# A change to a kernel

A Trainium2 kernel in raw Bass. Each change is traced through the code before it is run; then its result is given, and at the end why.

## The inputs

From the reference program:

~~~python
kernel_name = 'mk_flamingo_gated_d1_seqx_r4_5f485a'
~~~

The reference program's inputs, by name, type and shape:

~~~text
x: float32 [4, 512, 1024]
ctx_4096: float32 [4, 64, 1024]
g_xattn: float32 [1]
g_ffn: float32 [1]
L0_xattn_Wq: float32 [4096, 1024]
L0_xattn_Wk: float32 [1024, 1024]
L0_xattn_Wv: float32 [1024, 1024]
L0_xattn_Wd: float32 [1024, 4096]
L0_ffn_w_gate: float32 [512, 1024]
L0_ffn_s_wgate: float32 [512]
L0_ffn_w_up: float32 [512, 1024]
L0_ffn_s_wup: float32 [512]
L0_ffn_w_down: float32 [1024, 512]
L0_ffn_s_wdown: float32 [1024]
L0_ffn_inv_gate: float32 [1024]
L0_ffn_inv_up: float32 [1024]
L0_ffn_inv_inter: float32 [512]
~~~

## The kernel

This version passes the check below. Parts that the changes do not touch are left out, as marked.

~~~python
from contextlib import ExitStack
import numpy as np
import concourse.bass as bass
from concourse import mybir
F32 = mybir.dt.float32
F32R = mybir.dt.float32r
BF16 = mybir.dt.bfloat16
ACT = mybir.ActivationFunctionType
ALU = mybir.AluOpType
AX_X = mybir.AxisListType.X
P = 128
BATCH, SEQ, DIM = 4, 512, 1024
HEADS, KV_HEADS, HD, KEYS = 32, 8, 128, 64
FFN = 512
HALVES = 2
EC = DIM // P
FC = FFN // P
HTOK = BATCH * SEQ // HALVES
HTILES = HTOK // P
TILES = HALVES * HTILES
PTILES = SEQ // P
HKEYS = BATCH * KEYS // HALVES
PAIRS = HEADS // 2
UPP = HTILES // 2
GROUPS = KV_HEADS
UPG = 2 * UPP
UNITS = PAIRS * UPP
# ... lines 28 to 34 stand in the diff
MAGIC = 12582912.0
QMAX = 127.0
# ... lines 37 to 55 left out
def gated_block(nc, x, ctx_t, g_att, g_ffn, wq_t, wk_t, wv_t, wd_t, wg_t, wu_t, wo_t,
                s_gate, s_up, s_down, inv_gate, inv_up, inv_inter, consts, out):
    kv_dram = nc.dram_tensor("kv_scratch", (HALVES * GROUPS, P, 3, HKEYS), F32, kind="Internal").ap()
    x1_dram = nc.dram_tensor("x1_scratch", (TILES, P, DIM), F32, kind="Internal").ap()
    root = ExitStack()
    with root:
        def sem(name):
            return root.enter_context(nc.semaphore(name))
        def sb(stack, name, shape, dt):
            return stack.enter_context(nc.sbuf_tensor(name, [P] + shape, dt))
        cst = sb(root, "cst", [C_ATT], F32)
        eps = sb(root, "eps", [1], F32)
# ... lines 68 to 76 stand in the diff
        psum = root.enter_context(nc.psum_tensor("psum", [P, 8 * CH], F32))
# ... lines 78 to 94 stand in the diff
            with ExitStack() as over:
                xp_a = sb(over, "xp_a", [2, DIM], F32)
            vw_hi = sb(s, "vw_hi", [2, 2, DIM], F32R)
            with ExitStack() as over:
                xp_b = sb(over, "xp_b", [2, DIM], F32)
# ... lines 100 to 110 left out
            wq_st = sb(s, "wq_st", [2, CH], F32)
            wd_st = sb(s, "wd_st", [2, CH], F32)
            rot = sb(s, "rot", [2, CH], F32)
            red = sb(s, "red", [3, 4], F32)
# ... lines 115 to 125 stand in the diff
            uo = sb(s, "uo", [2, FFN], F32)
# ... lines 127 to 134 stand in the diff
            w_st = sb(s, "w_st", [3, EC * CH], F32)
            wg = sb(s, "wg", [EC, FFN], BF16)
            wu = sb(s, "wu", [EC, FFN], BF16)
            wo = sb(s, "wo", [FC, DIM], BF16)
            v_ig = sb(s, "v_ig", [DIM], F32)
            v_iu = sb(s, "v_iu", [DIM], F32)
            v_sd = sb(s, "v_sd", [DIM], F32)
# ... lines 142 to 158 stand in the diff
        wq_hi_done, wq_lo_done = sem("wq_hi_done"), sem("wq_lo_done")
        wd_hi_done, wd_lo_done = sem("wd_hi_done"), sem("wd_lo_done")
        k_in, v_in = sem("k_in"), sem("v_in")
        q_done, rope_mul, rope_done, qt_ps, qt_done = sem("q_done"), sem("rope_mul"), sem("rope_done"), sem("qt_ps"), sem("qt_done")
        s_done, mask_done, max_done, sub_done, exp_done = sem("s_done"), sem("mask_done"), sem("max_done"), sem("sub_done"), sem("exp_done")
        sum_done, rcp_done, p_done = sem("sum_done"), sem("rcp_done"), sem("p_done")
# ... lines 165 to 171 stand in the diff
        xb_in = [sem("xb_in0"), sem("xb_in1")]
        y_done, xg_done, xu_done = sem("y_done"), sem("xg_done"), sem("xu_done")
        amax_done, imax_done = sem("amax_done"), sem("imax_done")
        scale_done, inv_done, rg_done, ru_done = sem("scale_done"), sem("inv_done"), sem("rg_done"), sem("ru_done")
# ... lines 176 to 179 left out
        xi_done, iscale_done, iinv_done, ri_done = sem("xi_done"), sem("iscale_done"), sem("iinv_done"), sem("ri_done")
        ti_ps, qi_done, dn_ps = sem("ti_ps"), sem("qi_done"), sem("dn_ps")
        ogate_done, r_done, sum2_done = sem("ogate_done"), sem("r_done"), sem("sum2_done")
        out_store = [sem("out_store0"), sem("out_store1")]
# ... lines 184 to 195 stand in the diff
            return (xp_a if t < 4 else xp_b)[:, t % 2, :]
        def w_view(t):
            return t[:, :, :].rearrange("p b (c n) -> p b c n", n=256)
# ... lines 199 to 209 stand in the diff
                    sp.wait_ge(kv_hi_done, b - 1)
# ... lines 211 to 229 stand in the diff
                sp.dma_start(wq_st[:, k % 2, :], wq_t[0, :, k * CH:(k + 1) * CH]).then_inc(wq_in[k % 2], 16)
                sp.wait_ge(wd_hi_done, k - 1)
                sp.wait_ge(wd_lo_done, k - 1)
                sp.dma_start(wd_st[:, k % 2, :], wd_t[0, :, k * CH:(k + 1) * CH]).then_inc(wd_in[k % 2], 16)
# ... lines 234 to 253 left out
            for half in range(HALVES):
                with sp.Fori(0, GROUPS) as g:
                    for s in range(UPG):
# ... lines 257 to 261 left out
                            load_w(wd_st, wd_t, wd_hi_done, wd_lo_done, wd_in, pair, 2 * dt - 4, nxt)
                            load_w(wd_st, wd_t, wd_hi_done, wd_lo_done, wd_in, pair, 2 * dt - 3, nxt)
# ... lines 264 to 273 stand in the diff
                    for t in range(2, 6):
                        dst = xp_a if t < 4 else xp_b
                        sp.dma_start(dst[:, t % 2, :], x[HTILES + t, :, :]).then_inc(xl_in[t], 16)
                    for t in range(6, 8):
# ... lines 278 to 284 stand in the diff
            for w in (wq_in, wd_in):
                for k in range(2):
                    sp.wait_ge(w[k], 16 * 2 * (HALVES * PAIRS + 1))
            sp.wait_ge(wq_hi_done, 4 * (HALVES * PAIRS + 1))
# ... lines 289 to 305 stand in the diff
                        sp.wait_ge(y_done, i * 2 + (s + 1))
                        sp.dma_start(xa[:, s % 2, :], x1_dram[(i * 2 + (s + 2)) % TILES, :, :]).then_inc(xa_in[s % 2], 16)
                    if there(s - 2):
                        if there(s - 4):
                            sp.wait_ge(sum2_done, i * 2 + (s - 3))
                        sp.dma_start(xb[:, s % 2, :], x1_dram[i * 2 + (s - 2), :, :]).then_inc(xb_in[s % 2], 16)
# ... lines 312 to 318 stand in the diff
            for k in range(2):
                sp.wait_ge(xa_in[k], 16 * (TILES // 2 + 1))
                sp.wait_ge(out_store[k], 16 * (TILES // 2))
        @block.tensor
        def _(pe):
            def three(dst, a_hi, a_lo, b_hi, b_lo, start, stop):
# ... lines 325 to 334 stand in the diff
                    if m - 2 >= KVB:
                        pe.wait_ge(kv_out_lo, m - 1 - KVB)
                for j in range(2):
                    ins = pe.transpose(bank(2 + m % 2)[:, j * P:(j + 1) * P], kv_a[:, j * P:(j + 1) * P], ident)
                ins.then_inc(kv_tp, 1)
            for b in range(KVB):
                pe.wait_ge(kv_hi_done, b + 1)
                pe.wait_ge(kv_lo_done, b + 1)
# ... lines 343 to 348 stand in the diff
                    ins.then_inc(kv_ps, 1)
                    if m >= 1:
                        kv_turn(m - 1)
            kv_turn(2 * KVB - 1)
            for half in range(HALVES):
                for t in range(HTILES):
# ... lines 355 to 358 left out
                    for ec in range(EC):
                        ins = pe.transpose(bank(6 * (t % 2), 2)[:, ec * P:(ec + 1) * P],
# ... lines 361 to 364 left out
                def run(base, pair0, todo, there):
                    def queries(s, part):
# ... lines 367 to 376 left out
                        for ec in range(e0, e0 + 4):
                            ins = three(dst, xt_hi[:, ec, cols], xt_lo[:, ec, cols], w_view(wq_hi)[:, par, ec, :],
# ... lines 379 to 381 left out
                    def turn_queries(n):
                        pe.wait_ge(rope_done, base + (n + 1))
                        for j in range(4):
                            ins = pe.transpose(bank(T_BANK)[:, j * P:(j + 1) * P], rot[:, 0, j * P:(j + 1) * P], ident)
# ... lines 386 to 462 left out
            def ffn(i, todo, there):
                for s in todo:
# ... lines 465 to 476 left out
                    if there(s - 3):
                        pe.wait_ge(qi_clip, i * 2 + (s - 2))
                        for n in range(2):
                            for c in range(FC):
                                ins = pe.matmul(bank(6 + n), qi[:, (s - 3) % 2, c, :], wo[:, c, n * CH:(n + 1) * CH],
                                                start=(c == 0), stop=(c == FC - 1))
                        ins.then_inc(dn_ps, 1)
                    if there(s - 1):
# ... lines 485 to 487 left out
                        for ec in range(EC):
                            ins = pe.matmul(bank(5), qu[:, 1 - k, ec, :], wu[:, ec, :], start=(ec == 0), stop=(ec == EC - 1))
                        ins.then_inc(u_ps, 1)
                    if there(s):
                        pe.wait_ge(rg_done, i * 2 + (s + 1))
                        for ec in range(EC):
                            ins = pe.transpose(bank(0, 2)[:, ec * P:(ec + 1) * P], xg[:, k, ec * P:(ec + 1) * P], ident)
                        ins.then_inc(tg_ps, 1)
                    if there(s - 2):
# ... lines 497 to 499 left out
                        for c in range(FC):
                            ins = pe.transpose(bank(6)[:, c * P:(c + 1) * P], xi[:, k, c * P:(c + 1) * P], ident)
                        ins.then_inc(ti_ps, 1)
                    if there(s):
                        pe.wait_ge(ru_done, i * 2 + (s + 1))
                        for ec in range(EC):
                            ins = pe.transpose(bank(2, 2)[:, ec * P:(ec + 1) * P], xu[:, k, ec * P:(ec + 1) * P], ident)
                        ins.then_inc(tu_ps, 1)
            ffn(0, range(4), lambda n: n >= 0)
            with pe.Fori(2, TILES // 2) as i:
                ffn(i, range(2), lambda n: True)
# ... lines 511 to 520 stand in the diff
                act.wait_ge(kv_tp, m + 1)
                act.activation(k_all[:, g0:g0 + 2, cols] if m < KVB else v_all[:, 0, g0:g0 + 2, cols],
                               bank(2 + m % 2)[:, 0:KVC].rearrange("p (g k) -> p g k", g=2), ACT.Copy).then_inc(kv_out, 1)
# ... lines 524 to 526 left out
            def split_wd(k, count):
                act.wait_ge(wd_in[k % 2], count * 16)
                act.activation(wd_hi[:, k, :], wd_st[:, k % 2, :], ACT.Copy).then_inc(wd_hi_done, 1)
            for b in range(KVB):
                act.wait_ge(kv_in[b % 2], 16 * (b // 2 + 1))
# ... lines 532 to 556 stand in the diff
                        if n == 0 and hd == 0 and there(s - UPG):
                            act.wait_ge(o_ps, (base + (s - UPP)) * 4)
                        act.wait_ge(vw_ps, (pair0 + s // UPP) * 4 + (2 * n + hd + 1))
                        cols = slice(n * CH, (n + 1) * CH)
                        for bl in range(2):
                            rows = slice(64 * ((hd + bl) % 2), 64 * ((hd + bl) % 2) + 64)
                            act.activation(vw_hi[rows, par, bl, cols], bank(V_BANK + hd)[rows, :], ACT.Copy).then_inc(vw_hi_done, 1)
                    for s in todo:
                        par, dt = (s // UPP) % 2, s % UPP
                        nxt = pair0 + (s // UPP + 1)
                        if there(s) and dt < 2:
                            copy_values(s, 0)
                        if there(s):
                            if dt == 0 and there(s - UPP):
                                act.wait_ge(q_done, base + s)
                            split_wq(1 - par, dt, nxt * 2 + (dt // 2 + 1))
                        if there(s) and dt >= 2:
                            for k in (2 * dt - 4, 2 * dt - 3):
                                act.wait_ge(vw_ps, (pair0 + s // UPP) * 4 + (k + 1))
                                split_wd(k, nxt * 2 + (k // 2 + 1))
                        if there(s - 2):
                            act.wait_ge(pt_ps, base + (s - 1))
                            act.activation(pt_hi[:, s % 2, :, :], p_turned.rearrange("p (t n) -> p t n", t=2), ACT.Copy).then_inc(pt_hi_done, 1)
                        if there(s - 1):
                            act.wait_ge(qt_ps, base + s)
                            act.activation(q_t[:, :, :], bank(T_BANK).rearrange("p (j n) -> p j n", j=4), ACT.Copy).then_inc(qt_done, 1)
                        if there(s - 1):
                            act.wait_ge(sub_done, base + s)
# ... lines 585 to 601 stand in the diff
                               bias=shift2[:, bass.ds(n, 1)]).then_inc(y_done, 1)
            def ffn(i, todo, there):
                for s in todo:
                    k = s % 2
                    if there(s - 1):
                        act.wait_ge(tg_ps, i * 2 + s)
                        act.activation(qg[:, 1 - k, :, :].rearrange("p c n -> p (c n)"), bank(0, 2), ACT.Copy, bias=-MAGIC).then_inc(qg_done, 1)
                    if there(s - 3):
                        act.wait_ge(ti_ps, i * 2 + (s - 2))
                        act.activation(qi[:, (s - 3) % 2, :, :].rearrange("p c n -> p (c n)"), bank(6), ACT.Copy, bias=-MAGIC).then_inc(qi_done, 1)
                    if there(s - 1):
                        act.wait_ge(tu_ps, i * 2 + s)
                        act.activation(qu[:, 1 - k, :, :].rearrange("p c n -> p (c n)"), bank(2, 2), ACT.Copy, bias=-MAGIC).then_inc(qu_done, 1)
                    if there(s + 1):
                        if there(s - 1):
                            act.wait_ge(xu_done, i * 2 + s)
                            act.wait_ge(xg_done, i * 2 + s)
                        rows(i * 2 + (s + 1), 1 - k, i + (s + 1) // 2 + 1)
                    if there(s):
                        act.wait_ge(inv_done, i * 2 + (s + 1))
                        act.activation(xg[:, k, :], xg[:, k, :], ACT.Copy, scale=sc[:, k, 4:5], bias=MAGIC).then_inc(rg_done, 1)
                        act.activation(xu[:, k, :], xu[:, k, :], ACT.Copy, scale=sc[:, k, 5:6], bias=MAGIC).then_inc(ru_done, 1)
                    if there(s - 1):
                        act.wait_ge(go_done, i * 2 + s)
                        act.activation(sl[:, 1 - k, :], go[:, 1 - k, :], ACT.Silu).then_inc(sl_done, 1)
                    if there(s - 2):
                        act.wait_ge(iinv_done, i * 2 + (s - 1))
                        act.activation(xi[:, k, :], xi[:, k, :], ACT.Copy, scale=sc[:, k, 7:8], bias=MAGIC).then_inc(ri_done, 1)
                    if there(s) and s == 1 and not there(-1):
# ... lines 631 to 637 stand in the diff
        @block.gpsimd
# ... lines 639 to 646 stand in the diff
                lower(wq_lo[:, slot, cols], wq_st[:, k % 2, :], wq_hi[:, slot, cols], wq_lo_done)
            def split_wd(k, done):
                pool.wait_ge(wd_hi_done, done)
                lower(wd_lo[:, k, :], wd_st[:, k % 2, :], wd_hi[:, k, :], wd_lo_done)
# ... lines 651 to 653 left out
            for half in range(HALVES):
                def run(base, pair0, todo, there):
                    for s in todo:
                        par, dt = (s // UPP) % 2, s % UPP
                        if there(s - 1):
                            pool.wait_ge(rope_mul, base + s)
                            pool.tensor_tensor(rot[:, 0, :], rot[:, 0, :], rot[:, 1, :], ALU.add).then_inc(rope_done, 1)
                        if there(s):
                            split_wq(1 - par, dt, (pair0 + (s // UPP + 1)) * 4 + (dt + 1))
                        if there(s) and dt >= 2:
                            for k in (2 * dt - 4, 2 * dt - 3):
                                split_wd(k, (pair0 + (s // UPP + 1)) * 4 + (k + 1))
# ... lines 666 to 670 left out
            def ffn(i, todo, there):
                for s in todo:
                    k = s % 2
                    if there(s - 2):
                        pool.wait_ge(uo_done, i * 2 + (s - 1))
                        pool.wait_ge(sl_done, i * 2 + (s - 1))
                        pool.tensor_tensor(go[:, k, :], sl[:, k, :], uo[:, k, :], ALU.mult).then_inc(it_done, 1)
                    if there(s):
                        if there(s - 2):
                            pool.wait_ge(tu_ps, i * 2 + (s - 1))
                        pool.wait_ge(y_done, i * 2 + (s + 1))
                        pool.tensor_tensor(xu[:, k, :], yb[:, k, :], v_iu[:, :], ALU.mult).then_inc(xu_done, 1)
                    if there(s - 2):
                        pool.wait_ge(ib_done, i * 2 + (s - 1))
                        pool.tensor_tensor(xi[:, k, :], ib[:, k, :], v_ii[:, :], ALU.mult).then_inc(xi_done, 1)
                    if there(s - 4):
                        h = s % 2
                        pool.wait_ge(r_done, i * 2 + (s - 3))
                        pool.wait_ge(xb_in[h], (i + (s - 4) // 2) * 16 + 16)
                        pool.tensor_tensor(res[:, h, :], res[:, h, :], xb[:, h, :], ALU.add).then_inc(sum2_done, 1)
            ffn(0, range(4), lambda n: n >= 0)
            with pool.Fori(2, TILES // 2) as i:
                ffn(i, range(2), lambda n: True)
            ffn(0, range(TILES, TILES + 4), lambda n: n < TILES)
        @block.vector
        def _(dve):
# ... lines 697 to 708 stand in the diff
                if m >= KVB:
                    dve.tensor_copy(kv_a[:, :], bank(m % 2)[:, 0:KVC]).then_inc(kv_dve, 1)
                    return
                src, a, b = (v.rearrange("p (g d) -> p g d", g=2) for v in (bank(m % 2)[:, 0:KVC], kv_a[:, :], kv_b[:, :]))
# ... lines 713 to 720 stand in the diff
                g0, cols = 2 * (b % (KVB // 2)), slice(kt * P, (kt + 1) * P)
                dve.wait_ge(kv_out, m + 1)
                lower(v_all[:, 1, g0:g0 + 2, cols], bank(2 + m % 2)[:, 0:KVC].rearrange("p (g k) -> p g k", g=2),
                      v_all[:, 0, g0:g0 + 2, cols], kv_out_lo)
            def statistics(parts, src):
# ... lines 726 to 752 stand in the diff
                    if b >= 2:
                        dve.wait_ge(kv_ps, 2 * (b - 1))
                    lower(kv_lo[:, b % 2, :, :], kv_w[:, b % 2, :, :], kv_hi[:, b % 2, :, :], kv_lo_done)
                for m in (2 * b - 2, 2 * b - 1):
                    if m >= 0:
                        kv_rows(m)
# ... lines 759 to 778 stand in the diff
                    if half == 0:
                        if t >= 2:
                            dve.wait_ge(xt_ps, t - 1)
                        src = acc[:, t, :]
# ... lines 783 to 789 stand in the diff
                for t in range(HTILES):
                    dve.wait_ge(xt_hi_done, half * HTILES + t + 1)
                    lower(xt_lo[:, :, t * P:(t + 1) * P], bank(6 * (t % 2), 2).rearrange("p (c n) -> p c n", c=EC),
                          xt_hi[:, :, t * P:(t + 1) * P], xt_lo_done)
# ... lines 794 to 802 stand in the diff
                        cos = cst[:, C_COS + pt * HD:C_COS + (pt + 2) * HD].rearrange("p (t d) -> p t d", t=2)
                        sin = cst[:, C_SIN + pt * HD:C_SIN + (pt + 2) * HD].rearrange("p (t d) -> p t d", t=2)
                        dve.wait_ge(q_done, base + (n + 1))
# ... lines 806 to 809 left out
                        for a in range(2):
                            d, e = slice(64 * a, 64 * a + 64), slice(64 - 64 * a, 128 - 64 * a)
                            ins = dve.tensor_tensor(to[1][:, :, :, d], src[:, :, :, e],
# ... lines 813 to 835 left out
                    def add(n, c):
                        tile, cols = 2 * (n % UPP) + c // 2, slice((c % 2) * CH, (c % 2 + 1) * CH)
                        dve.wait_ge(o_ps, (base + n) * 4 + (c + 1))
                        src = bank(O_BANK + c % 2)
# ... lines 840 to 842 left out
                    def low_values(s, hd):
                        par, n = (s // UPP) % 2, s % UPP
                        cols = slice(n * CH, (n + 1) * CH)
                        for bl in range(2):
                            rows = slice(64 * ((hd + bl) % 2), 64 * ((hd + bl) % 2) + 64)
# ... lines 848 to 850 left out
                    for s in todo:
                        v = there(s) and s % UPP < 2
                        if there(s - 1):
# ... lines 854 to 859 stand in the diff
                        if there(s - 2):
                            dve.wait_ge(pt_hi_done, base + (s - 1))
                            lower(pt_lo[:, s % 2, :, :], p_turned.rearrange("p (t n) -> p t n", t=2), pt_hi[:, s % 2, :, :], pt_lo_done)
# ... lines 863 to 868 left out
                        if there(s - 2):
# ... lines 870 to 891 stand in the diff
            def greatest(top, src, done):
                dve.tensor_reduce(top, src, AX_X, ALU.max, apply_absolute_value=True).then_inc(done, 1)
            def clip(q, done):
                dve.tensor_scalar(q, q, QMAX, -QMAX, ALU.min, ALU.max).then_inc(done, 1)
            def ffn(i, todo, there):
                for s in todo:
# ... lines 898 to 936 left out
                    if there(s - 3):
# ... lines 938 to 942 left out
                        dve.scalar_tensor_tensor(out=res[:, h, :], in0=bank(6, 2), scalar=gscale[:, h:h + 1], in1=v_sd[:, :],
                                                 op0=ALU.mult, op1=ALU.mult).then_inc(r_done, 1)
                    if there(s - 2):
                        dve.tensor_tensor(gscale[:, k:k + 1], sc[:, k, 6:7], gates[:, 1:2], ALU.mult).then_inc(ogate_done, 1)
                    if there(s - 1):
# ... lines 948 to 954 stand in the diff
def kernel(x, ctx_4096, g_xattn, g_ffn, L0_xattn_Wq, L0_xattn_Wk, L0_xattn_Wv, L0_xattn_Wd, L0_ffn_w_gate, L0_ffn_s_wgate,
# ... lines 956 to 958 left out
    def rows(w, n):
# ... lines 960 to 979 left out
~~~

## The check

Each version is built for the chip and then run in the instruction-level simulator with its race detector on. The run must end, and the outputs must be finite and agree with the reference within bounds. A version can fail by a data race, a semaphore race, a deadlock, NaN or inf, wrong values, a read of memory that it has not written, or a refusal by the build. The simulator fills memory that was never written with NaN and refuses most reads of bytes that still belong to an earlier tile.

## Change 1, to the kernel above

~~~diff
--- before.py
+++ after.py
@@ -28,7 +28,6 @@
 CH = 512
 KVC = 256
 KVB = 2 * DIM // KVC
-SMALL = 3 * KVB + 12
 GAP = 18688 - 17408 - 1024 - 18
 SCALE = float(HD) ** -0.5
 EPS = 1e-5
@@ -68,9 +67,8 @@
         gates = sb(root, "gates", [2], F32)
         stat = sb(root, "stat", [2 * TILES, 6], F32)
         mv = sb(root, "mv", [TILES, 2], F32)
-        newton = sb(root, "newton", [3, TILES], F32)
+        newton = sb(root, "newton", [3, HTILES], F32)
         rstd1 = sb(root, "rstd1", [TILES], F32)
-        mean1 = sb(root, "mean1", [TILES], F32)
         rstd2 = sb(root, "rstd2", [TILES], F32)
         shift2 = sb(root, "shift2", [TILES], F32)
         ident = cst[:, C_ID:C_ID + P]
@@ -78,17 +76,17 @@
         def bank(b, n=1):
             return psum[:, b * CH:(b + n) * CH]
         with ExitStack() as s:
+            k_all = sb(s, "k_all", [GROUPS, BATCH * KEYS], F32)
+            v_all = sb(s, "v_all", [2, GROUPS, BATCH * KEYS], F32R)
             kcst = sb(s, "kcst", [C_ALL - C_ATT], F32)
+            kv_a = sb(s, "kv_a", [KVC], F32)
+            kv_b = sb(s, "kv_b", [KVC], F32)
             ctx = sb(s, "ctx", [EC, BATCH * KEYS], F32)
             ctx_hi = sb(s, "ctx_hi", [EC, BATCH * KEYS], F32R)
             ctx_lo = sb(s, "ctx_lo", [EC, BATCH * KEYS], F32R)
             kv_w = sb(s, "kv_w", [2, EC, KVC], F32)
             kv_hi = sb(s, "kv_hi", [2, EC, KVC], F32R)
             kv_lo = sb(s, "kv_lo", [2, EC, KVC], F32R)
-            kv_a = sb(s, "kv_a", [KVC], F32)
-            kv_b = sb(s, "kv_b", [KVC], F32)
-            k_all = sb(s, "k_all", [GROUPS, BATCH * KEYS], F32)
-            v_all = sb(s, "v_all", [2, GROUPS, BATCH * KEYS], F32R)
         with ExitStack() as s:
             pt_hi = sb(s, "pt_hi", [2, 2, P], F32R)
             pt_lo = sb(s, "pt_lo", [2, 2, P], F32R)
@@ -115,11 +113,8 @@
             xn = sb(s, "xn", [2, DIM], F32)
             acc = sb(s, "acc", [HTILES, DIM], F32)
         with ExitStack() as s:
-            xa = sb(s, "xa", [2, DIM], F32)
             xb = sb(s, "xb", [2, DIM], F32)
-            yb = sb(s, "yb", [2, DIM], BF16)
-            xg = sb(s, "xg", [2, DIM], F32)
-            xu = sb(s, "xu", [2, DIM], F32)
+            res = sb(s, "res", [2, DIM], F32)
             qg = sb(s, "qg", [2, EC, P], BF16)
             qu = sb(s, "qu", [2, EC, P], BF16)
             go = sb(s, "go", [2, FFN], F32)
@@ -127,8 +122,11 @@
             sl = sb(s, "sl", [2, FFN], F32)
             ib = sb(s, "ib", [2, FFN], BF16)
             qi = sb(s, "qi", [2, FC, P], BF16)
-            res = sb(s, "res", [2, DIM], F32)
             xi = sb(s, "xi", [2, FFN], F32)
+            xa = sb(s, "xa", [2, DIM], F32)
+            yb = sb(s, "yb", [2, DIM], BF16)
+            xg = sb(s, "xg", [2, DIM], F32)
+            xu = sb(s, "xu", [2, DIM], F32)
             sc = sb(s, "sc", [2, 8], F32)
             gscale = sb(s, "gscale", [2], F32)
             sb(s, "gap", [GAP], F32)
@@ -142,17 +140,20 @@
             v_ii = sb(s, "v_ii", [FFN], F32)
             v_sg = sb(s, "v_sg", [FFN], F32)
             v_su = sb(s, "v_su", [FFN], F32)
-        cst_in, kcst_in, ctx_in, gate_in = sem("cst_in"), sem("kcst_in"), sem("ctx_in"), sem("gate_in")
+        cst_in, kcst_in, gate_in = sem("cst_in"), sem("kcst_in"), sem("gate_in")
+        ctx_in = [sem("ctx_in0"), sem("ctx_in1")]
         kv_in = [sem("kv_in0"), sem("kv_in1")]
         eps_set, gate_done = sem("eps_set"), sem("gate_done")
-        ctx_hi_done, ctx_lo_done = sem("ctx_hi_done"), sem("ctx_lo_done")
+        ctx_hi_done = sem("ctx_hi_done")
+        ctx_lo_done = [sem("ctx_lo_done0"), sem("ctx_lo_done1")]
         kv_hi_done, kv_lo_done = sem("kv_hi_done"), sem("kv_lo_done")
         kv_ps, kv_dve, kv_tp, kv_out, kv_out_lo = sem("kv_ps"), sem("kv_dve"), sem("kv_tp"), sem("kv_out"), sem("kv_out_lo")
         kv_store = sem("kv_store")
         x_in = [sem(f"x_in{t}") for t in range(HTILES)]
-        xs_in = [sem("xs_in0"), sem("xs_in1")]
+        xs_in = sem("xs_in")
         xl_in = [sem(f"xl_in{t}") for t in range(HTILES)]
         part_done, stat_done, root_done, small_done, xn_done = sem("part_done"), sem("stat_done"), sem("root_done"), sem("small_done"), sem("xn_done")
+        norm2_done = sem("norm2_done")
         xt_ps, xt_hi_done, xt_lo_done = sem("xt_ps"), sem("xt_hi_done"), sem("xt_lo_done")
         wq_in = [sem("wq_in0"), sem("wq_in1")]
         wd_in = [sem("wd_in0"), sem("wd_in1")]
@@ -165,7 +166,7 @@
         pt_ps, pt_hi_done, pt_lo_done = sem("pt_ps"), sem("pt_hi_done"), sem("pt_lo_done")
         vw_ps, vw_hi_done, vw_lo_done = sem("vw_ps"), sem("vw_hi_done"), sem("vw_lo_done")
         o_ps, o_done = sem("o_ps"), sem("o_done")
-        x1_store = sem("x1_store")
+        x1_store = [sem(f"x1_store{t}") for t in range(HTILES)]
         fw_in = [sem("fw_in0"), sem("fw_in1"), sem("fw_in2")]
         fv_in, fw_done, wo_done = sem("fv_in"), sem("fw_done"), sem("wo_done")
         xa_in = [sem("xa_in0"), sem("xa_in1")]
@@ -184,12 +185,6 @@
         Q_BANK, T_BANK, S_BANK, O_BANK, V_BANK = 0, 2, 3, 4, 6
         scores = bank(S_BANK)[:, 0:2 * P]
         p_turned = bank(S_BANK)[:, 2 * P:4 * P]
-        stat_order = []
-        for b in range(KVB + 1):
-            stat_order += [b - 1] * (b >= 1) + [HTILES + b - 3] * (b >= 3)
-        stat_order += [TILES - 2, TILES - 1]
-        def taken(tile):
-            return stat_order.index(tile) + 1
         def rows_of(half, t):
             if half == 0 or t < 2 or t >= 6:
                 return xn[:, t % 2, :]
@@ -199,11 +194,10 @@
         block = root.enter_context(nc.Block())
         @block.sync
         def _(sp):
-            sp.dma_start(ctx[:, :, :], ctx_t).then_inc(ctx_in, 16)
-            def stat_rows(t):
-                if t >= 2:
-                    sp.wait_ge(part_done, taken(HTILES + t - 2))
-                sp.dma_start(xn[:, t % 2, :], x[HTILES + t, :, :]).then_inc(xs_in[t % 2], 16)
+            def load_ctx(c):
+                rows = slice(c * EC // 2, (c + 1) * EC // 2)
+                sp.dma_start(ctx[:, rows, :], ctx_t[:, rows, :]).then_inc(ctx_in[c], 16)
+            load_ctx(0)
             for b in range(KVB):
                 w, n = (wk_t, b) if b < KVB // 2 else (wv_t, b - KVB // 2)
                 if b >= 2:
@@ -211,19 +205,16 @@
                     sp.wait_ge(kv_lo_done, b - 1)
                 sp.dma_start(kv_w[:, b % 2, :, :], w[:, :, n * KVC:(n + 1) * KVC]).then_inc(kv_in[b % 2], 16)
                 if b == 0:
+                    load_ctx(1)
                     sp.dma_start(cst[:, :], consts[:, 0:C_ATT]).then_inc(cst_in, 16)
                     sp.dma_start(kcst[:, :], consts[:, C_ATT:C_ALL]).then_inc(kcst_in, 16)
                 if b == 1:
                     sp.dma_start(gates[:, 0:1], g_att.partition_broadcast(P)).then_inc(gate_in, 16)
                     sp.dma_start(gates[:, 1:2], g_ffn.partition_broadcast(P)).then_inc(gate_in, 16)
                 sp.dma_start(acc[:, b, :], x[b, :, :]).then_inc(x_in[b], 16)
-                if b >= 2:
-                    stat_rows(b - 2)
             for k in range(2):
                 sp.dma_start(wq_st[:, k, :], wq_t[0, :, k * CH:(k + 1) * CH]).then_inc(wq_in[k], 16)
                 sp.dma_start(wd_st[:, k, :], wd_t[0, :, k * CH:(k + 1) * CH]).then_inc(wd_in[k], 16)
-            stat_rows(6)
-            stat_rows(7)
             for k in range(2, 4):
                 sp.wait_ge(wq_hi_done, k - 1)
                 sp.wait_ge(wq_lo_done, k - 1)
@@ -264,10 +255,15 @@
                         if s == 0:
                             sp.wait_ge(vw_ps, g * 8 + (half * GROUPS * 8 + 2))
                             sp.dma_start(k_t[:, :], kv_dram[g + half * GROUPS, :, 0, :]).then_inc(k_in, 16)
+                        if half == 0 and s == 1:
+                            sp.wait_ge(xt_ps, HTILES)
+                            sp.wait_ge(part_done, g + HTILES)
+                            sp.dma_start(xn[:, 0, :], x[g + HTILES, :, :]).then_inc(xs_in, 16)
                         if s == 6:
                             sp.wait_ge(vw_ps, g * 8 + (half * GROUPS * 8 + 8))
                             load_v((g + (half * GROUPS + 1)) % (HALVES * GROUPS))
                 if half == 0:
+                    sp.wait_ge(part_done, TILES)
                     for t in range(2):
                         sp.dma_start(xn[:, t, :], x[HTILES + t, :, :]).then_inc(xl_in[t], 16)
                     sp.wait_ge(o_ps, (UNITS - UPP) * 4)
@@ -278,7 +274,7 @@
                         sp.wait_ge(xt_ps, HTILES + t - 5)
                         sp.dma_start(xn[:, t - 6, :], x[HTILES + t, :, :]).then_inc(xl_in[t], 16)
                     for t in range(HTILES):
-                        sp.wait_ge(x1_store, 16 * HTILES)
+                        sp.wait_ge(x1_store[t], 16)
                         sp.wait_ge(part_done, TILES + t + 1)
                         sp.dma_start(acc[:, t, :], x[HTILES + t, :, :]).then_inc(x_in[t], 16)
             sp.wait_ge(q_done, HALVES * UNITS)
@@ -289,17 +285,14 @@
             sp.wait_ge(wq_lo_done, 4 * (HALVES * PAIRS + 1))
             sp.wait_ge(wd_hi_done, 4 * (HALVES * PAIRS + 1))
             sp.wait_ge(wd_lo_done, 4 * (HALVES * PAIRS + 1))
+            for k in range(2):
+                sp.dma_start(xa[:, k, :], x1_dram[k, :, :]).then_inc(xa_in[k], 16)
             for n, w in enumerate((wg_t, wu_t)):
                 sp.dma_start(w_st[:, n, :], w).then_inc(fw_in[n], 16)
             sp.dma_start(w_st[:, 2, :], wo_t).then_inc(fw_in[2], 16)
             sp.wait_ge(qt_ps, HALVES * UNITS)
             for dst, src in ((v_ig, inv_gate), (v_iu, inv_up), (v_sd, s_down), (v_ii, inv_inter), (v_sg, s_gate), (v_su, s_up)):
                 sp.dma_start(dst[:, :], src.partition_broadcast(P)).then_inc(fv_in, 16)
-            sp.wait_ge(x1_store, TILES * 16)
-            sp.wait_ge(part_done, 2 * TILES)
-            sp.wait_ge(v_in, 32 * (HALVES * GROUPS + 1))
-            for k in range(2):
-                sp.dma_start(xa[:, k, :], x1_dram[k, :, :]).then_inc(xa_in[k], 16)
             def run(i, todo, there):
                 for s in todo:
                     if there(s):
@@ -312,7 +305,11 @@
                     if there(s - 3):
                         sp.wait_ge(sum2_done, i * 2 + (s - 2))
                         sp.dma_start(out[i * 2 + (s - 3), :, :], res[:, (s - 3) % 2, :]).then_inc(out_store[(s - 3) % 2], 16)
+            sp.wait_ge(o_ps, HALVES * UNITS * 4)
+            sp.wait_ge(v_in, 32 * (HALVES * GROUPS + 1))
             run(0, range(4), lambda n: n >= 0)
+            for t in range(HTILES):
+                sp.wait_ge(x1_store[t], 32)
             with sp.Fori(2, TILES // 2) as i:
                 run(i, range(2), lambda n: True)
             run(0, range(TILES, TILES + 3), lambda n: n < TILES)
@@ -325,10 +322,9 @@
                 pe.matmul(dst, a_hi, b_hi, start=start, stop=False)
                 pe.matmul(dst, a_hi, b_lo, start=False, stop=False)
                 return pe.matmul(dst, a_lo, b_hi, start=False, stop=stop)
-            pe.wait_ge(ctx_hi_done, 1)
-            pe.wait_ge(ctx_lo_done, 1)
-            pe.wait_ge(cst_in, 16)
             def kv_turn(m):
+                if m == 0:
+                    pe.wait_ge(cst_in, 16)
                 pe.wait_ge(kv_dve, m + 1)
                 if m >= 2:
                     pe.wait_ge(kv_out, m - 1)
@@ -343,6 +339,9 @@
                 for kt in range(2):
                     m = 2 * b + kt
                     for ec in range(EC):
+                        if m == 0 and ec % (EC // 2) == 0:
+                            pe.wait_ge(ctx_hi_done, 2 * ec // EC + 1)
+                            pe.wait_ge(ctx_lo_done[2 * ec // EC], 1)
                         cols = slice(kt * P, (kt + 1) * P)
                         ins = three(bank(m % 2)[:, 0:KVC], ctx_hi[:, ec, cols], ctx_lo[:, ec, cols],
                                     kv_hi[:, b % 2, ec, :], kv_lo[:, b % 2, ec, :], ec == 0, ec == EC - 1)
@@ -511,10 +510,11 @@
             ffn(0, range(TILES, TILES + 3), lambda n: n < TILES)
         @block.scalar
         def _(act):
-            act.wait_ge(gate_in, 32)
-            act.activation(gates[:, :], gates[:, :], ACT.Tanh).then_inc(gate_done, 1)
-            act.wait_ge(ctx_in, 16)
-            act.activation(ctx_hi[:, :, :], ctx[:, :, :], ACT.Copy).then_inc(ctx_hi_done, 1)
+            def split_ctx(c):
+                rows = slice(c * EC // 2, (c + 1) * EC // 2)
+                act.wait_ge(ctx_in[c], 16)
+                act.activation(ctx_hi[:, rows, :], ctx[:, rows, :], ACT.Copy).then_inc(ctx_hi_done, 1)
+            split_ctx(0)
             def kv_copy(m):
                 b, kt = m // 2, m % 2
                 g0, cols = 2 * (b % (KVB // 2)), slice(kt * P, (kt + 1) * P)
@@ -532,25 +532,30 @@
                 if b >= 2:
                     act.wait_ge(kv_ps, 2 * (b - 1))
                 act.activation(kv_hi[:, b % 2, :, :], kv_w[:, b % 2, :, :], ACT.Copy).then_inc(kv_hi_done, 1)
+                if b == 0:
+                    split_ctx(1)
                 if b >= 2:
                     kv_copy(2 * (b - 2))
                     kv_copy(2 * (b - 2) + 1)
             for m in range(2 * KVB - 4, 2 * KVB):
                 kv_copy(m)
+            act.wait_ge(eps_set, 1)
+            def root(n, half):
+                act.wait_ge(stat_done, HTILES * n)
+                act.activation(newton[:, 0, :], mv[:, half * HTILES:(half + 1) * HTILES, 1], ACT.Sqrt, bias=eps[:, 0:1]).then_inc(root_done, 1)
+            root(1, 0)
             for k in range(4):
                 split_wq(0, k, k // 2 + 1)
                 split_wd(k, k // 2 + 1)
-            act.wait_ge(eps_set, 1)
-            def root(n):
-                act.wait_ge(stat_done, TILES * n)
-                act.activation(newton[:, 0, :], mv[:, :, 1], ACT.Sqrt, bias=eps[:, 0:1]).then_inc(root_done, 1)
-            root(1)
-            act.wait_ge(kv_store, 16 * 6)
+            act.wait_ge(gate_in, 32)
+            act.activation(gates[:, :], gates[:, :], ACT.Tanh).then_inc(gate_done, 1)
             for half in range(HALVES):
                 for t in range(HTILES):
                     act.wait_ge(xt_ps, half * HTILES + t + 1)
                     act.activation(xt_hi[:, :, t * P:(t + 1) * P],
                                    bank(6 * (t % 2), 2).rearrange("p (c n) -> p c n", c=EC), ACT.Copy).then_inc(xt_hi_done, 1)
+                if half == 1:
+                    root(3, 0)
                 def run(base, pair0, todo, there):
                     def copy_values(s, hd):
                         par, n = (s // UPP) % 2, s % UPP
@@ -585,17 +590,22 @@
                             act.activation(prob[:, :, :], prob[:, :, :], ACT.Exp, scale=SCALE).then_inc(exp_done, 1)
                         if there(s) and dt < 2:
                             copy_values(s, 1)
+                        if s >= UNITS:
+                            store_rows(s - UNITS)
+                def store_rows(n):
+                    act.wait_ge(o_done, (half * UNITS + UNITS - UPP + n + 1) * 4)
+                    for t in (2 * n, 2 * n + 1):
+                        act.dma_start(x1_dram[half * HTILES + t, :, :], acc[:, t, :]).then_inc(x1_store[t], 16)
                 run(half * UNITS, half * PAIRS, range(UPG), lambda n: n >= 0)
                 with act.Fori(1, GROUPS) as g:
                     run(g * UPG + half * UNITS, g * 2 + half * PAIRS, range(UPG), lambda n: True)
+                if half == 0:
+                    root(2, 1)
                 run(half * UNITS, half * PAIRS, range(UNITS, UNITS + 3), lambda n: n < UNITS)
-                act.wait_ge(o_done, (half + 1) * UNITS * 4)
-                for t in range(HTILES):
-                    act.dma_start(x1_dram[half * HTILES + t, :, :], acc[:, t, :]).then_inc(x1_store, 16)
-            root(2)
+                store_rows(UPP - 1)
             act.wait_ge(fw_in[0], 16)
             act.activation(wg[:, :, :].rearrange("p c n -> p (c n)"), w_st[:, 0, :], ACT.Copy).then_inc(fw_done, 1)
-            act.wait_ge(small_done, SMALL)
+            act.wait_ge(norm2_done, 1)
             def rows(n, k, at):
                 act.wait_ge(xa_in[k], at * 16)
                 act.activation(yb[:, k, :], xa[:, k, :], ACT.Identity, scale=rstd2[:, bass.ds(n, 1)],
@@ -631,7 +641,10 @@
                         act.wait_ge(fw_in[2], 16)
                         act.activation(wo[:, :, :].rearrange("p c n -> p (c n)"), w_st[:, 2, :], ACT.Copy).then_inc(wo_done, 1)
             rows(0, 0, 1)
-            ffn(0, range(4), lambda n: n >= 0)
+            ffn(0, range(2), lambda n: n >= 0)
+            root(4, 1)
+            ffn(0, range(2, 4), lambda n: n >= 0)
+            act.wait_ge(norm2_done, 2)
             with act.Fori(2, TILES // 2 - 1) as i:
                 ffn(i, range(2), lambda n: True)
             ffn(0, range(TILES - 2, TILES + 3), lambda n: n < TILES)
@@ -639,8 +652,8 @@
         def _(pool):
             def lower(dst, full, hi, done):
                 pool.tensor_tensor(dst, full, hi.bitcast(F32), ALU.subtract).then_inc(done, 1)
-            pool.wait_ge(ctx_hi_done, 1)
-            lower(ctx_lo[:, :, :], ctx[:, :, :], ctx_hi[:, :, :], ctx_lo_done)
+            pool.wait_ge(ctx_hi_done, 2)
+            lower(ctx_lo[:, EC // 2:, :], ctx[:, EC // 2:, :], ctx_hi[:, EC // 2:, :], ctx_lo_done[1])
             def split_wq(slot, k, done):
                 pool.wait_ge(wq_hi_done, done)
                 cols = slice(k * CH, (k + 1) * CH)
@@ -697,12 +710,15 @@
             dve.memset(eps[:, 0:1], EPS).then_inc(eps_set, 1)
             def lower(dst, full, hi, done):
                 dve.tensor_tensor(dst, full, hi.bitcast(F32), ALU.subtract).then_inc(done, 1)
-            dve.wait_ge(kcst_in, 16)
+            dve.wait_ge(ctx_hi_done, 1)
+            lower(ctx_lo[:, 0:EC // 2, :], ctx[:, 0:EC // 2, :], ctx_hi[:, 0:EC // 2, :], ctx_lo_done[0])
             kcos = kcst[:, 0:HD].unsqueeze(1).broadcast_to([P, 2, HD])
             ksin = kcst[:, HD:2 * HD].unsqueeze(1).broadcast_to([P, 2, HD])
-            chain = 0
+            small = 0
             def kv_rows(m):
-                nonlocal chain
+                nonlocal small
+                if m == 0:
+                    dve.wait_ge(kcst_in, 16)
                 dve.wait_ge(kv_ps, m + 1)
                 if m >= 1:
                     dve.wait_ge(kv_tp, m)
@@ -713,8 +729,8 @@
                 dve.tensor_tensor(a, src, kcos, ALU.mult).then_inc(small_done, 1)
                 for d, e in ((slice(0, 64), slice(64, 128)), (slice(64, 128), slice(0, 64))):
                     dve.tensor_tensor(b[:, :, d], src[:, :, e], ksin[:, :, d], ALU.mult).then_inc(small_done, 1)
-                chain += 3
-                dve.wait_ge(small_done, chain)
+                small += 3
+                dve.wait_ge(small_done, small)
                 dve.tensor_tensor(kv_a[:, :], kv_a[:, :], kv_b[:, :], ALU.add).then_inc(kv_dve, 1)
             def kv_low(m):
                 b, kt = m // 2, m % 2
@@ -726,27 +742,30 @@
                 for n in range(2):
                     ins = dve.bn_stats(stat[:, 2 * parts + n, :], src[:, n * CH:(n + 1) * CH])
                 ins.then_inc(part_done, 1)
-            def aggregate(t):
-                dve.bn_aggr(mv[:, t, :], stat[:, 2 * t:2 * t + 2, :]).then_inc(stat_done, 1)
-            def reciprocal_root(n, done, at):
+            def aggregate(half, parts):
+                dve.wait_ge(part_done, parts)
+                for t in range(half * HTILES, (half + 1) * HTILES):
+                    dve.bn_aggr(mv[:, t, :], stat[:, 2 * t:2 * t + 2, :]).then_inc(stat_done, 1)
+            def reciprocal_root(n, half, done):
+                nonlocal small
                 dve.wait_ge(root_done, n)
                 dve.reciprocal(newton[:, 1, :], newton[:, 0, :]).then_inc(small_done, 1)
-                dve.wait_ge(small_done, at + 1)
+                dve.wait_ge(small_done, small + 1)
                 dve.tensor_tensor(newton[:, 2, :], newton[:, 1, :], newton[:, 1, :], ALU.mult).then_inc(small_done, 1)
-                dve.wait_ge(small_done, at + 2)
-                dve.scalar_tensor_tensor(out=newton[:, 2, :], in0=mv[:, :, 1], scalar=eps[:, 0:1], in1=newton[:, 2, :],
-                                         op0=ALU.add, op1=ALU.mult).then_inc(small_done, 1)
-                dve.wait_ge(small_done, at + 3)
+                dve.wait_ge(small_done, small + 2)
+                dve.scalar_tensor_tensor(out=newton[:, 2, :], in0=mv[:, half * HTILES:(half + 1) * HTILES, 1], scalar=eps[:, 0:1],
+                                         in1=newton[:, 2, :], op0=ALU.add, op1=ALU.mult).then_inc(small_done, 1)
+                dve.wait_ge(small_done, small + 3)
                 dve.tensor_scalar(newton[:, 2, :], newton[:, 2, :], -0.5, 1.5, ALU.mult, ALU.add).then_inc(small_done, 1)
-                dve.wait_ge(small_done, at + 4)
-                dve.tensor_tensor(done, newton[:, 1, :], newton[:, 2, :], ALU.mult).then_inc(small_done, 1)
-            def row_statistics(tile):
-                if tile < HTILES:
-                    dve.wait_ge(x_in[tile], 16)
-                    statistics(tile, acc[:, tile, :])
-                else:
-                    dve.wait_ge(xs_in[tile % 2], 16 * ((tile - HTILES) // 2 + 1))
-                    statistics(tile, xn[:, tile % 2, :])
+                dve.wait_ge(small_done, small + 4)
+                dve.tensor_tensor(done[:, half * HTILES:(half + 1) * HTILES], newton[:, 1, :], newton[:, 2, :], ALU.mult).then_inc(small_done, 1)
+                small += 5
+                dve.wait_ge(small_done, small)
+            def second_norm(n, half):
+                reciprocal_root(n, half, rstd2)
+                tiles = slice(half * HTILES, (half + 1) * HTILES)
+                dve.scalar_tensor_tensor(out=shift2[:, tiles], in0=mv[:, tiles, 0], scalar=-1.0, in1=rstd2[:, tiles],
+                                         op0=ALU.mult, op1=ALU.mult).then_inc(norm2_done, 1)
             for b in range(KVB + 1):
                 if b < KVB:
                     dve.wait_ge(kv_hi_done, b + 1)
@@ -759,20 +778,12 @@
                     if m - 2 >= KVB:
                         kv_low(m - 2)
                 if b >= 1:
-                    row_statistics(b - 1)
-                if b >= 3:
-                    row_statistics(HTILES + b - 3)
+                    dve.wait_ge(x_in[b - 1], 16)
+                    statistics(b - 1, acc[:, b - 1, :])
+            aggregate(0, HTILES)
             kv_low(2 * KVB - 2)
             kv_low(2 * KVB - 1)
-            row_statistics(TILES - 2)
-            row_statistics(TILES - 1)
-            dve.wait_ge(part_done, TILES)
-            for t in range(TILES):
-                aggregate(t)
-            dve.wait_ge(stat_done, TILES)
-            dve.tensor_copy(mean1[:, :], mv[:, :, 0]).then_inc(small_done, 1)
-            reciprocal_root(1, rstd1[:, :], 3 * KVB + 1)
-            dve.wait_ge(small_done, 3 * KVB + 6)
+            reciprocal_root(1, 0, rstd1)
             for half in range(HALVES):
                 def normalise(t):
                     tile = half * HTILES + t
@@ -783,7 +794,7 @@
                     else:
                         dve.wait_ge(xl_in[t], 16)
                         src = rows_of(half, t)
-                    dve.tensor_scalar(rows_of(half, t), src, mean1[:, tile:tile + 1], rstd1[:, tile:tile + 1],
+                    dve.tensor_scalar(rows_of(half, t), src, mv[:, tile, 0:1], rstd1[:, tile:tile + 1],
                                       ALU.subtract, ALU.mult).then_inc(xn_done, 1)
                 normalise(0)
                 normalise(1)
@@ -794,9 +805,9 @@
                     if t + 2 < HTILES:
                         normalise(t + 2)
                 if half == 1:
-                    for t in range(HTILES):
-                        statistics(t, acc[:, t, :])
-                def run(base, pair0, todo, there):
+                    aggregate(0, TILES + HTILES)
+                    second_norm(3, 0)
+                def run(base, pair0, todo, there, group):
                     def rope(n):
                         pt = 2 * (n % 2)
                         src = bank(Q_BANK + n % 2).rearrange("p (t h d) -> p t h d", t=2, h=2)
@@ -854,6 +865,9 @@
                             rope(s - 1)
                         if there(s - 2):
                             softmax_b(s - 2)
+                        new_rows = half == 0 and there(s) and s % UPG == 4
+                        if new_rows:
+                            dve.wait_ge(xs_in, group * 16 + 16)
                         if there(s - 3):
                             add(s - 3, 1)
                             add(s - 3, 2)
@@ -870,22 +884,24 @@
                             add(s - 2, 0)
                         if v:
                             low_values(s, 1)
-                run(half * UNITS, half * PAIRS, range(UPG), lambda n: n >= 0)
+                        if new_rows:
+                            for n in range(2):
+                                ins = dve.bn_stats(stat[:, bass.ds(group * 2 + (2 * HTILES + n), 1), :], xn[:, 0, n * CH:(n + 1) * CH])
+                            ins.then_inc(part_done, 1)
+                        if s >= UNITS:
+                            new_statistics(s - UNITS)
+                def new_statistics(n):
+                    dve.wait_ge(o_done, (half * UNITS + UNITS - UPP + n + 1) * 4)
+                    for t in (2 * n, 2 * n + 1):
+                        statistics(half * HTILES + t, acc[:, t, :])
+                run(half * UNITS, half * PAIRS, range(UPG), lambda n: n >= 0, 0)
                 with dve.Fori(1, GROUPS) as g:
-                    run(g * UPG + half * UNITS, g * 2 + half * PAIRS, range(UPG), lambda n: True)
-                run(half * UNITS, half * PAIRS, range(UNITS, UNITS + 3), lambda n: n < UNITS)
-            dve.wait_ge(o_done, HALVES * UNITS * 4)
-            for t in range(HTILES):
-                statistics(HTILES + t, acc[:, t, :])
-            dve.wait_ge(part_done, 2 * TILES)
-            for t in range(TILES):
-                aggregate(t)
-            at = 3 * KVB + 6
-            dve.wait_ge(stat_done, 2 * TILES)
-            reciprocal_root(2, rstd2[:, :], at)
-            dve.wait_ge(small_done, at + 5)
-            dve.scalar_tensor_tensor(out=shift2[:, :], in0=mv[:, :, 0], scalar=-1.0, in1=rstd2[:, :],
-                                     op0=ALU.mult, op1=ALU.mult).then_inc(small_done, 1)
+                    run(g * UPG + half * UNITS, g * 2 + half * PAIRS, range(UPG), lambda n: True, g)
+                if half == 0:
+                    aggregate(1, TILES)
+                    reciprocal_root(2, 1, rstd1)
+                run(half * UNITS, half * PAIRS, range(UNITS, UNITS + 3), lambda n: n < UNITS, 0)
+                new_statistics(UPP - 1)
             dve.wait_ge(fw_in[1], 16)
             dve.tensor_copy(wu[:, :, :].rearrange("p c n -> p (c n)"), w_st[:, 1, :]).then_inc(fw_done, 1)
             dve.wait_ge(fv_in, 16 * 6)
@@ -948,7 +964,10 @@
                         dve.wait_ge(u_ps, i * 2 + s)
                         dve.scalar_tensor_tensor(out=uo[:, 1 - k, :], in0=bank(5), scalar=sc[:, 1 - k, 3:4], in1=v_su[:, :],
                                                  op0=ALU.mult, op1=ALU.mult).then_inc(uo_done, 1)
-            ffn(0, range(4), lambda n: n >= 0)
+            ffn(0, range(2), lambda n: n >= 0)
+            aggregate(1, 2 * TILES)
+            second_norm(4, 1)
+            ffn(0, range(2, 4), lambda n: n >= 0)
             with dve.Fori(2, TILES // 2) as i:
                 ffn(i, range(2), lambda n: True)
             ffn(0, range(TILES, TILES + 3), lambda n: n < TILES)
~~~

### Trace

1. Hunks in order.
- `SMALL` goes. `newton` becomes [3, 8] and `mean1` goes.
- KV stage: `k_all`, `v_all`, `kv_a`, `kv_b` move to the front. FFN stage: `res` moves forward; `xa`, `yb`, `xg`, `xu` move behind `xi`.
- Semaphores: `ctx_in`, `ctx_lo_done` become pairs, `xs_in` one, `x1_store` eight; `norm2_done` is new.
- SP: ctx comes in two halves; second-half rows load per group into `xn[:, 0, :]`; `xa` loads earlier; a new `o_ps` wait; `v_in` is now waited after the `xa` loads; `x1_store` is waited per tile.
- PE: ctx waits split by `ec`; `cst_in` is waited in `kv_turn(0)`.
- ACT: `split_ctx`, four `root` calls, late Tanh, `kv_store` wait removed, `store_rows`.
- Pool lowers ctx half 1 and DVE half 0. DVE statistics, aggregation and Newton steps work per half.

2. Constants: HTILES=8, TILES=16, UPP=4, UPG=8, UNITS=64, KVB=8, EC=8.

3. Ctx halves. `slice(c * EC // 2, (c + 1) * EC // 2)` gives 0:4 and 4:8. PE at m=0, ec=0 waits `ctx_hi_done` 1 and `ctx_lo_done[0]`; at ec=4, `2 * ec // EC`=1, so it waits 2 and `ctx_lo_done[1]`. DVE lowers 0:4 after 1, Pool lowers 4:8 after 2. ACT runs `split_ctx(1)` after `kv_hi` of b=0, and SP issues `load_ctx(1)` after kv_w 0. No wait points backwards.

4. KV layout in 4-byte words: k_all 0-2048, v_all 2048-6144, kcst to 6400, kv_a and kv_b to 6912, ctx to 8960, ctx_hi to 11008, ctx_lo to 13056, kv_w to 17152, kv_hi to 21248, kv_lo to 25344. The size is unchanged.

5. Does the dropped `act.wait_ge(kv_store, 16 * 6)` expose k_all and v_all? Attention starts with pt_hi 0-512, pt_lo 512-1024, vw_hi 1024-5120. All are written after PE has used K or V data reloaded from `kv_dram`. That reload needs the stores finished, and on one semaphore only the full 96 proves it, since the Trainium skill says partial counts of DMAs in flight do not tell which data landed. SP's wait is in lines 234 to 253, left out and untouched. `vw_ps` then orders ACT's write to vw_hi. Tensors further up cover ctx_hi, kv_w, kv_hi, kv_lo; ACT reaches `split_wq` only after `kv_copy(15)`, which waits `kv_tp` 16, after PE's last KV matmul.

6. FFN layout: xb 0-2048, res 2048-4096, qg to 5120, qu to 6144, go, uo, sl to 9216, ib, qi to 10240, xi to 11264, xa to 13312, yb to 14336, xg, xu to 18432, sc and gscale 18450, then gap. The sum is unchanged. Lines 100 to 110 are left out, so what xa covers cannot be proved. SP does wait `q_done` 128, all `wq_in`/`wd_in` and all hi/lo counts before loading xa, which frees query weights and turned rows. The low part, xb, is loaded after `sp.wait_ge(o_ps, HALVES * UNITS * 4)`, when PE has read pt and vw.

7. Can the last V prefetch land on an FFN buffer? SP waits `v_in` 32*17 before `run`. ACT at s=1 calls `rows(2, 0, 2)`, needing `xa_in[0]` 32, which SP issues only after that wait. Silu for item 0 comes later in ACT's s=1, and Pool's product at s=2 waits `sl_done`, so ib, xi and qi follow it.

8. Second-half rows. SP at s=1 of group g waits `xt_ps` 8 and `part_done` g+8, then loads `x[g + 8]`. DVE at s=4 waits `xs_in` 16g+16 and writes stat rows 16+2g+n. g=0: part 8 to 9; g=3: 11 to 12; g=7: 15 to 16. One load is in flight at a time. At the tail s=64..66 `there(s)` is false. In half 1 both sides are off. SP's next write to xn waits `part_done` 16.

9. Is the dynamic output legal? `stat[:, bass.ds(...), :]` is [P,1,6] where the passing form is [P,6]: six elements per partition, a unit dimension, in SBUF. Group is the int 0 in the prologue and a register expression later. `shift2[:, bass.ds(n, 1)]` shows the indexing form on an operand. Whether the builder of bn_stats accepts three dimensions is not printed; this remains a residual risk.

10. Counts. `part_done`: 8 first-half, 16 second-half, 24 and 32 for the x1 rows. Aggregates wait 8, 16, 24, 32 and leave `stat_done` 8, 16, 24, 32; `root(n, ...)` waits 8n with n=1..4 and halves 0,1,0,1, matching DVE's calls. `small` goes 24 after eight K rows, then 29, 34, 39, 44, with five increments per root. The aggregates, the roots and `small` are all Python-level code outside Fori.

11. Overwritten statistics. `aggregate(0, 24)` rewrites mv 0-7 after half 1's normalise calls, which read mv 8-15. mv 8-15 is rewritten only in the FFN phase. ACT's earlier mv reads are closed by `root_done`; newton[0] is rewritten after DVE's reads because `small_done` was waited before the next aggregates. The DRAIN does not make same-engine reads safe, says the Trainium skill, so the waits matter: each Newton step has one, and mv is covered through `root_done`.

12. Barriers. `root(2, 1)` sits after the Fori on ACT; DVE aggregates after its own Fori. ACT's s=63 needs DVE events from s=63 at most. `root(3, 0)` follows ACT's last xt_hi, which DVE needs first, so there is no cycle. `root(4, 1)` follows s=1 on both engines. ACT's s=1 emits `qg_done` 1, `qu_done` 1, `sl_done` 1 and `y_done` 3. The printed DVE work with `there(s - 1)` uses item 0 at s=1. Lines 898 to 936 are left out.

13. Early stores. At s=64, n=0 the wait is (64-4+0+1)*4=244, reached by unit 60's adds at DVE s=63. n=1 needs 248 after s=64; n=2 needs 252 after s=65; n=3, after the run, needs 256. Units 60+n close tiles 2n, 2n+1 by `tile = 2 * (n % UPP) + c // 2`, so acc is final. ACT never needs a DVE step that waits on ACT's next step. Half 1 adds the same counts plus 256.

14. Reload of acc[t] waits `x1_store[t]` 16 and `part_done` 17+t, raised in tile order. `x1_store[t]` reaches 32 only by half 1's store, after SP passed 16. The first FFN part reads x1 tiles 0 to 5, all half 0; tile 6 onward follows the 32 waits.

15. norm2. rows(0) to rows(4) use half 0 entries, covered by `norm2_done` 1. `norm2_done` 2 is waited before the ACT Fori, whose i=3, s=1 reads entry 8. DVE's writes to rstd2 and shift2 8:16 are disjoint from the reads before that.

16. Late Tanh. The visible DVE KV code has no `gate_done` wait, so ACT's wait for `stat_done` 8 ahead of Tanh makes no cycle. Removed names have no visible readers.

17. No fault is found. The riskiest new access is the early load of xa into its moved place, closed by the `q_done` wait ahead of it; next is the three-dimensional bn_stats output. The forecast is a pass, with doubt left on the hidden layout and the barrier in FFN step 1.

Verdict before the run: it passes the check (chance of passing: 80 in 100).

### Result

The version passed the check.

## Why change 1 passed

A near version deadlocked:

~~~text
DeadlockException: Deadlock detected!
simulate(): machine quiescent with 9 timeline(s) still parked — deadlock:
  Core 0: DVE waits for ACT, ACT waits for SP, SP waits for DVE.
  The program has branches, so an instruction said to be still to come may never run.
  Core 0: DVE is stuck at I-6651 (TensorTensor, kernel.py:712): pt_hi_done (Sem170) is 11 and must be >= 12. ACT I-4869 (Activation, kernel.py:584) adds 1 on each pass of its loop, and ACT is stuck in that loop at I-4975; 25 more instructions would add to it.
[cut]
~~~

From that version to this one:

~~~diff
--- before.py
+++ after.py
@@ -256,5 +256,5 @@
                             sp.wait_ge(vw_ps, g * 8 + (half * GROUPS * 8 + 2))
                             sp.dma_start(k_t[:, :], kv_dram[g + half * GROUPS, :, 0, :]).then_inc(k_in, 16)
-                        if half == 0 and s == 4:
+                        if half == 0 and s == 1:
                             sp.wait_ge(xt_ps, HTILES)
                             sp.wait_ge(part_done, g + HTILES)
@@ -866,5 +866,5 @@
                         if there(s - 2):
                             softmax_b(s - 2)
-                        new_rows = half == 0 and there(s) and s % UPG == 12
+                        new_rows = half == 0 and there(s) and s % UPG == 4
                         if new_rows:
                             dve.wait_ge(xs_in, group * 16 + 16)
~~~

The place where this change could most easily have stopped is the handshake for the second-half rows. On SP, each group of half 0 runs `sp.wait_ge(part_done, g + HTILES)` before loading `xn[:, 0, :]`. After the eight first-half increments, only DVE's `new_rows` block can raise `part_done` inside the group loop. The rule comes from the code: one increment per group is needed, so 8 serves g=0, 9 serves g=1, and 15 serves g=7.

`s % UPG == 4` is true once in each group, because UPG is 8. DVE then waits `xs_in` at 16g+16 and adds one to `part_done`.

The near version tested `s % UPG == 12`. A remainder modulo 8 is never 12, so `part_done` stayed at 8. SP would pass g=0 and stop at g=1, waiting for 9. The message fits: `pt_hi_done` is 11 and DVE needs 12, which is base 8 with s=5, in group 1. ACT waits for SP, likely for a weight load that SP issues after its stuck wait; the cut message does not name that pair. "SP waits for DVE" is the missing increment.

The near version also issued the SP load at s=4 instead of s=1. Either edit alone was not run.

On a chip. No chip run of this version is shown, and a pass in the simulator leaves that open.

The trace in hindsight. The forecast was right. Step 8 decided it: it paired SP's wait at g+8 with DVE's `xs_in` wait and ran `part_done` "g=0: part 8 to 9" through "g=7: 15 to 16", exactly the chain the near version broke. The pass settles step 9's doubt about the `bn_stats` output with a unit dimension: build and simulator took it. It also settles, for the simulator, the barrier of step 12. Steps 5, 6 and 12 rested partly on left-out lines: the `kv_store` wait, what `xa` covers, and DVE's FFN body. Step 17 ranked the `xa` load as riskiest; no run shown tests that ranking.

To carry over. When a load in a loop waits on a count that only a conditional block on another engine raises, evaluate that condition over the real index range and confirm one increment per trip. A remainder compared with a number at or above its modulus never fires.
